# A change to a kernel

A Trainium2 kernel in raw Bass. Each change is traced through the code before it is run; then its result is given, and at the end why.

## The inputs

From the reference program:

~~~python
kernel_name = 'mk_xattn_seq_d2_seqx_r4_6e86c1'
~~~

The reference program's inputs, by name, type and shape:

~~~text
x: float32 [8, 256, 256]
ctx_1024: float32 [8, 256, 256]
mask_Bx1xSxS2_bk0: bool [8, 1, 256, 256]
mask_Bx1xSxS2_bf1: bool [8, 1, 256, 256]
mask_BxSxS2_ik1: int32 [8, 256, 256]
L0_xattn_sWq: float32 [256, 256]
L0_xattn_sbq: float32 [256]
L0_xattn_sWk: float32 [256, 256]
L0_xattn_sbk: float32 [256]
L0_xattn_sWv: float32 [256, 256]
L0_xattn_sbv: float32 [256]
L0_xattn_sWo: float32 [256, 256]
L0_xattn_sbo: float32 [256]
L0_xattn_cWq: float32 [256, 256]
L0_xattn_cbq: float32 [256]
L0_xattn_cWk: float32 [256, 256]
L0_xattn_cbk: float32 [256]
L0_xattn_cWv: float32 [256, 256]
L0_xattn_cbv: float32 [256]
L0_xattn_cWo: float32 [256, 256]
L0_xattn_cbo: float32 [256]
L0_xattn_W1: float32 [256, 1024]
L0_xattn_b1: float32 [1024]
L0_xattn_W2: float32 [1024, 256]
L0_xattn_b2: float32 [256]
L1_xattn_W_Q: float32 [256, 256]
L1_xattn_W_K: float32 [256, 256]
L1_xattn_W_V: float32 [256, 256]
L1_xattn_W_O: float32 [256, 256]
L1_xattn_gamma: float32 [256]
L1_xattn_beta: float32 [256]
~~~

## The kernel

This version passes the check below. Parts that the changes do not touch are left out, as marked.

~~~python
from contextlib import ExitStack
import numpy as np
import concourse.bass as bass
from concourse import mybir
P = 128
BATCH, TOKENS, WIDTH, HEADS, HIDDEN = 8, 256, 256, 16, 1024
HEAD = WIDTH // HEADS
STAGES = 3
UNITS = STAGES * BATCH
# ... lines 10 to 35 stand in the diff
ALL_BLOCKED = TOKENS * BLOCKED
HUGE = 3.0e38
EPS = 1e-5
NEWTON = 3
NEWTON_OPS = 4 * NEWTON
# ... lines 41 to 47 left out
AXIS = mybir.AxisListType
# ... lines 49 to 52 left out
        self.u_min = 2 * n_min + p
        self.stage = self.u_min // BATCH
        self.valid = 0 <= self.u_min < UNITS
        self.batch = self.u - BATCH * self.stage
def reached(eng, sem, unit, per, count, back=0):
    least = per * (unit.u_min - back) + count
    if unit.u_min - back >= 0 and least > 0:
        eng.wait_ge(sem, unit.u * per + (count - per * back))
def landed(eng, sem, unit, per, back=0, count=None):
    if unit.u_min - 2 * back >= 0:
        eng.wait_ge(sem[unit.p], (unit.n - back) * per + (per if count is None else count))
def previous(unit):
    return Unit(unit.n - (1 - unit.p), (unit.u_min - 1) // 2, 1 - unit.p)
def apart(eng, sem):
    eng.sem_inc(sem, 1)
# ... lines 68 to 85 left out
def run_steps(eng, body, before=None):
    for run, (first, end) in enumerate(steps()):
        if before and run in before:
            before[run]()
        def two_steps(i):
            for par in range(2):
                def at(ahead):
                    o = par + ahead
                    return Unit(i + o // 2, first + o // 2, o % 2)
                body(*[at(ahead) for ahead in AHEAD])
        if end - first == 1:
            two_steps(first)
        else:
            with eng.Fori(first, end) as i:
                two_steps(i)
# ... lines 101 to 111 stand in the diff
        def sb(name, shape, dt=F32):
            return ctx.enter_context(nc.sbuf_tensor(name, shape, dt))
        def sem(name):
            return ctx.enter_context(nc.semaphore(name))
        def sem2(name):
            return [sem(f"{name}{p}") for p in range(2)]
        def two(name, shape, dt=F32):
            return [sb(f"{name}{p}", shape, dt) for p in range(2)]
        w = [{c: sb(f"w{c}{s}", [P, 2, HALVES, WIDTH], F32R) for c in "qkv"} for s in range(2)]
# ... lines 121 to 124 left out
        cols = sb("cols", [P, 2, 4, HALVES])
        zero_col = sb("zero_col", [P, HALVES])
        b1 = sb("b1", [P, HIDDEN // P])
        b2 = sb("b2", [P, HALVES])
        gamma = sb("gamma", [P, WIDTH])
# ... lines 130 to 138 stand in the diff
        xkv_parts = sb("xkv_parts", [P, 2, HALVES, TOKENS], F32R)
        raw32 = sb("raw32", [P, 2, HALVES, TOKENS], I32)
        raw_words = raw32[:, :, :, 0:TOKENS // 4]
        raw8 = raw32[:].bitcast(U8)[:, :, :, 0:TOKENS]
# ... lines 143 to 156 stand in the diff
        probs = sb("probs", [P, BLOCKS, BLOCK_SLOTS, HALVES * TOKENS])
        bias_c = two("bias_c", [P, HALVES, TOKENS], BF16)
        v_c = two("v_c", [P, HALVES, HEADS, 32])
        sums = sb("sums", [P, GROUPS, TOKENS])
        rcp = sb("rcp", [P, HALVES, HEADS])
        res = two("res", [P, HALVES, TOKENS])
# ... lines 163 to 173 left out
        ps_a = bank("ps_a")
        ps_s = [bank(f"ps_s{i}") for i in range(2)]
        ps_t = [bank(f"ps_t{i}") for i in range(2)]
        ps_o = bank("ps_o")
# ... lines 178 to 189 stand in the diff
        res_ready, stored = sem2("res_ready"), sem2("stored")
        count_mm, q_mm, k_mm, v_mm = sem("count_mm"), sem("q_mm"), sem("k_mm"), sem("v_mm")
        m_turned, s_mm, t_mm, pv_mm = sem("m_turned"), sem("s_mm"), sem("t_mm"), sem("pv_mm")
        sums_turned, ctx_turned, o_mm = sem("sums_turned"), sem("ctx_turned"), sem("o_mm")
# ... lines 194 to 200 stand in the diff
        d_done, ln_stats, ln_aggr, ln_gamma, ln_out = (
# ... lines 202 to 208 stand in the diff
                return zero_col
            return cols[:, stage, "qkvo".index(which)]
# ... lines 211 to 221 left out
        def _(sp):
# ... lines 223 to 235 left out
            def load_mask(e):
# ... lines 237 to 239 left out
                raw = raw32 if e.stage == 2 else raw_words
                for o in range(2):
                    sp.dma_start(raw[:, o], t[f"mask{e.stage}"][e.batch, o].rearrange("(t p) q -> p t q", p=P)
                                 ).then_inc(mask_ready[e.p], 16)
# ... lines 244 to 262 stand in the diff
                apart(sp, sp_passed)
                x_in = t["x"][d.batch] if d.stage == 0 else x_wait[d.u]
                sp.dma_start(res[d.p][:], feat(x_in)).then_inc(res_ready[d.p], 16)
# ... lines 266 to 294 left out
            sp.dma_start(cols[:], t["cols"]).then_inc(cols_in, 16)
            run_steps(sp, step)
            for p in range(2):
                sp.wait_ge(stored[p], 16 * UNITS // 2)
        @block.tensor
        def _(pe):
# ... lines 301 to 416 stand in the diff
            def turn_ctx(d):
                reached(pe, normed, d, 2, 2)
                for f in range(HALVES):
                    for q in range(HALVES):
                        last = nc.tensor.transpose(ps_d[0][:, f * TOKENS + q * P:f * TOKENS + (q + 1) * P],
                                                   ctx_tok[:, q, f * P:(f + 1) * P], ident[:])
                last.then_inc(ctx_turned, 1)
# ... lines 424 to 443 left out
            def hidden(d, m2):
                if m2 == 0 and d.u_min == BATCH:
                    pe.wait_ge(ffn_in, 32)
                if m2 == 0:
                    pe.wait_ge(y_set, (d.batch + 1) * 2)
                elif m2 > 1:
                    pe.wait_ge(relu_done, d.batch * 8 + 2 * (m2 - 1))
                for m in range(2):
                    for k in range(HALVES):
                        o = (2 * m2 + m) * P
# ... lines 454 to 508 stand in the diff
            run_steps(pe, step, {1: lambda: pe.wait_ge(wo_in, 16), 4: all_of_late})
        @block.vector
# ... lines 511 to 525 stand in the diff
                reached(dve, q_lo, a, 1, 1, back=1)
                apart(dve, dve_passed)
                reached(dve, q_mm, a, 1, 1)
                for m in range(HALVES):
                    nc.vector.scalar_tensor_tensor(out=qf[:, m], in0=ps_a[:, m * TOKENS:(m + 1) * TOKENS],
                                                   scalar=col(a.stage, "q")[:, m:m + 1], in1=some[:],
                                                   op0=ALU.add, op1=ALU.mult).then_inc(q_out, 1)
            def row_max(b, slot):
                reached(dve, s_mm, b, HEADS, slot + 1)
# ... lines 535 to 551 stand in the diff
                nc.vector.tensor_tensor(mx_parts[:, :, :, 1], mx[c.p][:, :, j], mx_parts[:, :, :, 0].bitcast(F32),
                                        ALU.subtract).then_inc(max_lo, 1)
            def normalise(d, q):
                reached(dve, sums_turned, d, HALVES, q + 1)
                reached(dve, normed, d, 2, 2, back=1)
                nc.vector.reciprocal(rcp[:, q], ps_d[q][:].rearrange("p (s c) -> p s c", c=32)[:, :, HEAD]
                                     ).then_inc(rcp_set, 1)
                reached(dve, ctx_turned, d, 1, 1, back=1)
                reached(dve, rcp_set, d, 2, q + 1)
                of = ps_d[q][:].rearrange("p (s c) -> p s c", c=32)[:, :, 0:HEAD]
                to = ctx_tok[:, q].rearrange("p (s r) -> p s r", r=HEAD)
                nc.vector.tensor_tensor(to, of, rcp[:, q, :, None].broadcast_to([P, HEADS, HEAD]),
                                        ALU.mult).then_inc(normed, 1)
# ... lines 565 to 619 left out
            def first_parts():
                for i, c in enumerate("qkv"):
                    dve.wait_ge(w_hi, i + 1)
# ... lines 623 to 631 stand in the diff
                for k in range(HEADS):
                    for j, of in ((0, b), (1, c)):
                        if of.valid and k == AT["dve_max_lo"][j]:
# ... lines 635 to 645 stand in the diff
                        residual(d)
                    if d.valid and d.stage == 2 and k == AT["dve_norm"]:
# ... lines 648 to 655 left out
            run_steps(dve, step, {4: lambda: dve.wait_ge(late_in, 16 * LATE)})
        @block.scalar
# ... lines 658 to 670 stand in the diff
                nc.scalar.copy(k_parts[:, 0], kf[:]).then_inc(k_hi, 1)
            def copied_before(a):
                if a.u_min >= 1:
                    for j in range(BLOCKS):
                        landed(act, stack_ready[j], previous(a), STACK_COPIES)
            def split_x(e):
                landed(act, in_ready, e, 32)
                reached(act, v_mm, e, 1, 1, back=1)
                if e.stage == 0:
                    nc.scalar.copy(xq_parts[:, 0], xq[:]).then_inc(x_hi, 2)
                else:
                    for x, parts in ((xq, xq_parts), (xkv, xkv_parts)):
                        nc.scalar.copy(parts[:, 0], x[:]).then_inc(x_hi, 1)
            def part_q(a):
# ... lines 685 to 696 stand in the diff
                nc.scalar.copy(mx_parts[:, :, :, 0], mx[c.p][:, :, j]).then_inc(max_hi, 1)
            def take_max(c, j):
                reached(act, m_turned, c, BLOCKS, j + 1)
# ... lines 700 to 704 left out
            def take_v(b):
                reached(act, v_mm, b, 1, 1)
                reached(act, pv_mm, b, BLOCKS, BLOCKS, back=2)
                nc.scalar.copy(v_c[b.p][:, :, :, 0:HEAD], ps_a[:].rearrange("p (m s r) -> p m s r", m=HALVES, r=HEAD)
                               ).then_inc(v_out, 1)
# ... lines 710 to 721 left out
            def take_ctx(d):
                reached(act, ctx_turned, d, 1, 1)
                reached(act, o_mm, d, 1, 1, back=1)
                for f in range(HALVES):
                    nc.scalar.activation(ctx_feat[:, f], ps_d[0][:, f * TOKENS:(f + 1) * TOKENS], ACT.Identity,
                                         bias=col(d.stage, "v")[:, f:f + 1]).then_inc(ctx_out, 1)
            def relu(d, m2):
                act.wait_ge(hid_mm, d.batch * 4 + (m2 + 1))
                for m in range(2):
                    nc.scalar.activation(hid[:, 2 * m2 + m], ps_d[m2 % 2][:, m * TOKENS:(m + 1) * TOKENS], ACT.Relu,
                                         bias=b1[:, 2 * m2 + m:2 * m2 + m + 1]).then_inc(relu_done, 1)
            def step(e, a, b, c, d):
# ... lines 734 to 770 stand in the diff
            act.dma_start(wo[0][:], feat(t["wo0"])).then_inc(wo_in, 16)
            act.wait_ge(const_set, CONSTS)
            nc.scalar.activation(mx[0][:, 0, 0, 0], zero_col[:, 0:1].broadcast_to([P, BLOCK_PAIRS]), ACT.Exp).then_inc(table_set, 1)
            act.wait_ge(table_set, 1)
# ... lines 775 to 777 left out
            def split_stage(s, which, landed_, count):
                def split():
                    act.wait_ge(landed_, 16 * count)
                    for c in which:
                        nc.scalar.copy(w[s % 2][c][:, 0], landing(s, c)).then_inc(w_hi, 1)
                return split
# ... lines 784 to 787 left out
            run_steps(act, step, {3: split_stage(1, "qkv", late_in, LATE), 4: load_ffn,
                                  6: split_stage(2, "q", last_in, 1), 7: split_stage(2, "kv", last_in, 3)})
        @block.gpsimd
        def _(pool):
            def lo_x(e):
                for i, (x, parts) in enumerate(((xq, xq_parts), (xkv, xkv_parts))[0:1 if e.stage == 0 else 2]):
                    reached(pool, x_hi, e, 2, 2 if e.stage == 0 else i + 1)
                    nc.gpsimd.tensor_tensor(parts[:, 1], x[:], parts[:, 0].bitcast(F32), ALU.subtract
                                            ).then_inc(x_lo, 2 if e.stage == 0 else 1)
            def lo_q(a):
                reached(pool, q_hi, a, 1, 1)
                nc.gpsimd.tensor_tensor(q_parts[:, 1], qf[:], q_parts[:, 0].bitcast(F32), ALU.subtract
                                        ).then_inc(q_lo, 1)
            def lo_k(a):
                reached(pool, k_hi, a, 1, 1)
                nc.gpsimd.tensor_tensor(k_parts[:, 1], kf[:], k_parts[:, 0].bitcast(F32), ALU.subtract
                                        ).then_inc(k_lo, 1)
            def blocked(unit):
# ... lines 806 to 816 stand in the diff
                apart(pool, pool_passed)
                raw, is_ = blocked(a)
                nc.gpsimd.tensor_scalar(bias[a.p][:], raw[:, 1], is_, BLOCKED, ALU.is_equal, ALU.mult).then_inc(bias_set, 1)
            def hand_over(a):
# ... lines 821 to 827 stand in the diff
                    now, new = rstd[:, i % 2], rstd[:, (i + 1) % 2]
                    done = d.batch * NEWTON_OPS + 4 * i
                    nc.gpsimd.tensor_tensor(newton[:, 0], now, now, ALU.mult).then_inc(rstd_set, 1)
                    pool.wait_ge(rstd_set, done + 1)
                    nc.gpsimd.tensor_tensor(newton[:, 1], newton[:, 0], var_eps[:], ALU.mult).then_inc(rstd_set, 1)
# ... lines 833 to 839 left out
            def step(e, a, b, c, d):
                for k in range(HEADS):
                    if a.valid and k == AT["pool_bias"]:
                        set_bias(a)
                    if a.valid and k == AT["pool_lo_q"]:
                        lo_q(a)
                    if a.valid and k == AT["pool_lo_k"]:
# ... lines 847 to 874 stand in the diff
                    pool.wait_ge(w_hi, 3 * s + "qkv".index(c) + 1)
                    nc.gpsimd.tensor_tensor(part[:, 1], landing(s, c), part[:, 0].bitcast(F32), ALU.subtract
                                            ).then_inc(w_lo_late, 1)
# ... lines 878 to 890 left out
            def load_late():
# ... lines 892 to 895 left out
                for to, name in ((b1, "b1"), (b2, "b2")):
# ... lines 897 to 903 stand in the diff
    from concourse import bacc
    from concourse.bass_utils import run_bass_kernel_spmd
    a = {k: np.asarray(v) for k, v in inputs.items()}
# ... lines 907 to 909 left out
        return np.stack([np.swapaxes(mask, 1, 2), mask], axis=1)
# ... lines 911 to 915 left out
    ins = {
# ... lines 917 to 924 left out
        "cols": np.concatenate([columns(a[f"L0_xattn_{s}b{c}"][order[c]]) for s in "sc" for c in "qkvo"], axis=1
# ... lines 926 to 934 stand in the diff
    nc = bacc.Bacc("TRN2", target_bir_lowering=False, num_devices=1)
    arrays, tensors = {}, {}
    for name, v in ins.items():
# ... lines 938 to 943 left out
~~~

## The check

Each version is built for the chip and then run in the instruction-level simulator with its race detector on. The run must end, and the outputs must be finite and agree with the reference within bounds. A version can fail by a data race, a semaphore race, a deadlock, NaN or inf, wrong values, a read of memory that it has not written, or a refusal by the build. The simulator fills memory that was never written with NaN and refuses most reads of bytes that still belong to an earlier tile.

## Change 1, to the kernel above

~~~diff
--- before.py
+++ after.py
@@ -10,26 +10,25 @@
 HALVES = WIDTH // P
 PAIRS = HEADS // 2
 PARTS = 3
-HALF_ROWS = PARTS * HEAD
-STACK_ROWS = 2 * HALF_ROWS
-MAX_ROWS = STACK_ROWS + 4
+TILE = 64
+ROW_STEP = TILE // HEAD
+MAX_STEP = TILE // 2
+MAX_ROW = PARTS
 BLOCKS = 2
 BLOCK_PAIRS = PAIRS // BLOCKS
 BLOCK_SLOTS = HEADS // BLOCKS
-STACK_COPIES = 16 * 2 * PARTS
+STACK_COPIES = 16 * (2 * PARTS + 1)
 GROUPS = 4
-LAG = 14
+LAG = 15
 FIRST_T = HEADS - LAG
 AT = {
-    "pe_turn_sums": (3, 3), "dve_normalise": (3, 3), "pe_turn_ctx": 5, "act_take_ctx": 5,
-    "pe_project_out": ((7, 7), (6, 6), (6, 6)), "dve_residual": (8, 7), "dve_norm": 7, "pool_rstd": 9,
-    "dve_norm_out": (11, 14, 15), "pe_hidden": (9, 10, 10, 11), "act_relu": (9, 10, 10, 11),
-    "pe_ffn_out": (12, 13, 14, 14), "dve_ffn_residual": (14, 15),
-    "act_max_hi": (8, 0), "dve_max_lo": (9, 1), "pe_turn_max": (10, 3), "act_take_max": (10, 3),
-    "pe_weigh": (8, 0), "act_take_sums": (9, 1),
-    "pool_bias": 1, "pool_hand_over": 14, "pool_bias_t": 14, "pe_count": 3, "dve_some": 3,
-    "pe_q": (4, 4), "dve_take_q": 4, "act_part_q": 5, "pool_lo_q": 6, "pe_k": (5, 5), "act_take_k": 6, "act_part_k": (7, 6, 6), "pool_lo_k": 8,
-    "act_k_first": (13, 4), "pe_v": (12, 13), "act_take_v": 1, "act_x_hi": 14, "pool_x_lo": 14,
+    "pe_weigh": (10, 10, 0, 2), "act_take_sums": (11, 2), "pe_count": 2, "dve_some": 2,
+    "act_max_hi": (8, 0), "dve_max_lo": (9, 1), "pe_turn_max": (10, 4), "act_take_max": (10, 4),
+    "pe_q": 4, "dve_take_q": 4, "act_part_q": 5, "pool_lo_q": 5, "pe_k": 6, "act_take_k": 6, "act_part_k": 7, "pool_lo_k": 8,
+    "pe_v": 14, "act_take_v": 2, "act_x_hi": 15, "pool_x_lo": 15, "pool_bias": 1, "pool_hand_over": 2, "pool_bias_a": 10,
+    "pe_turn_sums": (8, 4, 4), "dve_normalise": (8, 4, 4), "pe_turn_ctx": (10, 6, 6), "act_take_ctx": (10, 6, 6),
+    "pe_project_out": (12, 8, 8), "dve_residual": (12, 8), "dve_norm": 8, "pool_rstd": 9, "dve_norm_out": (12, 14, 15),
+    "pe_hidden": (10, 10, 12, 12), "act_relu": (10, 10, 12, 12), "dve_ffn_residual": (15, 15),
 }
 SCALE = HEAD ** -0.5
 BLOCKED = -2.0 ** 100
@@ -101,11 +100,13 @@
 def block_of(slot):
     return slot // BLOCK_SLOTS
 def pair_of(slot):
-    return slot % BLOCK_SLOTS // 4 * 2 + slot % 2
-def second(slot):
-    return slot // 2 % 2
+    return slot % BLOCK_SLOTS // 2
+def tile_of(slot):
+    return slot % 2
 def head_of(slot):
-    return block_of(slot) * BLOCK_SLOTS + second(slot) * BLOCK_PAIRS + pair_of(slot)
+    return block_of(slot) * BLOCK_SLOTS + tile_of(slot) * BLOCK_PAIRS + pair_of(slot)
+def of_tile(slot):
+    return slice(TILE * tile_of(slot), TILE * (tile_of(slot) + 1))
 def build(nc, t):
     ctx = ExitStack()
     with ctx:
@@ -130,9 +131,7 @@
         beta = sb("beta", [P, WIDTH])
         ident = sb("ident", [P, P])
         ones = sb("ones", [P, P], BF16)
-        sign = sb("sign", [P, 1])
-        only_first = sb("only_first", [STACK_ROWS, 1])
-        max_sign = sb("max_sign", [2 * 4 * BLOCK_PAIRS, TOKENS], F32R)
+        zero_rows = sb("zero_rows", [4 * BLOCK_PAIRS, TOKENS])
         xq = sb("xq", [P, HALVES, TOKENS])
         xkv = sb("xkv", [P, HALVES, TOKENS])
         xq_parts = sb("xq_parts", [P, 2, HALVES, TOKENS], F32R)
@@ -143,14 +142,13 @@
         some = sb("some", [P, TOKENS], BF16)
         bias = two("bias", [P, HALVES, TOKENS], BF16)
         ident16 = sb("ident16", [P, P], BF16)
-        bias_a = sb("bias_a", [P, HALVES, TOKENS], BF16)
+        bias_a = two("bias_a", [P, HALVES, TOKENS], BF16)
         qf = sb("qf", [P, HALVES, TOKENS])
         kf = sb("kf", [P, HALVES, TOKENS])
         q_parts = sb("q_parts", [P, 2, HALVES, TOKENS], F32R)
         k_parts = sb("k_parts", [P, 2, HALVES, TOKENS], F32R)
         q_stack = [two(f"q_stack_{j}_", [P, BLOCK_PAIRS, TOKENS], F32R) for j in range(BLOCKS)]
-        k_first = [two(f"k_first_{j}_", [P, BLOCK_PAIRS, TOKENS], F32R) for j in range(BLOCKS)]
-        k_second = [two(f"k_second_{j}_", [P, BLOCK_PAIRS, TOKENS], F32R) for j in range(BLOCKS)]
+        k_stack = [two(f"k_stack_{j}_", [P, BLOCK_PAIRS, TOKENS], F32R) for j in range(BLOCKS)]
         mx = two("mx", [P, HALVES, BLOCKS, 2, BLOCK_PAIRS])
         mx_parts = sb("mx_parts", [P, HALVES, 2, 2, BLOCK_PAIRS], F32R)
         m_rows = sb("m_rows", [4 * BLOCK_PAIRS, TOKENS], F32R)
@@ -178,12 +176,11 @@
         ps_d = [bank(f"ps_d{i}") for i in range(2)]
         x_wait = nc.dram_tensor("x_wait", [UNITS, WIDTH, TOKENS], F32).ap()
         first_in = {c: sem(f"first_in_{c}") for c in "qkv"}
-        cols_in, ident_in, signs_in, wo_in, sign_in, sign_set = (
-            sem("cols_in"), sem("ident_in"), sem("signs_in"), sem("wo_in"), sem("sign_in"), sem("sign_set"))
-        only_in, table_set = sem("only_in"), sem("table_set")
+        cols_in, ident_in, wo_in = sem("cols_in"), sem("ident_in"), sem("wo_in")
+        stacks_set, table_set = sem("stacks_set"), sem("table_set")
         late_in, last_in, ffn_in = sem("late_in"), sem("last_in"), sem("ffn_in")
         w_hi, w_lo_first, w_lo_late, x_hi, x_lo = sem("w_hi"), sem("w_lo_first"), sem("w_lo_late"), sem("x_hi"), sem("x_lo")
-        const_set, ident_set, k_cols_set = sem("const_set"), sem("ident_set"), sem("k_cols_set")
+        const_set, ident_set = sem("const_set"), sem("ident_set")
         in_ready, mask_ready = sem2("in_ready"), sem2("mask_ready")
         stack_ready = [sem2(f"stack_ready_{j}_") for j in range(BLOCKS)]
         m_ready = [sem2(f"m_ready_{j}_") for j in range(BLOCKS)]
@@ -194,7 +191,7 @@
         hid_mm, ffn_mm = sem("hid_mm"), sem("ffn_mm")
         bias_set, bias_a_set, some_set, handed = sem("bias_set"), sem("bias_a_set"), sem("some_set"), sem("handed")
         q_out, k_out, v_out = sem("q_out"), sem("k_out"), sem("v_out")
-        q_hi, k_hi, q_lo, k_lo, k_first_set = sem("q_hi"), sem("k_hi"), sem("q_lo"), sem("k_lo"), sem("k_first_set")
+        q_hi, k_hi, q_lo, k_lo = sem("q_hi"), sem("k_hi"), sem("q_lo"), sem("k_lo")
         max_set, max_hi, max_lo, m_out = sem("max_set"), sem("max_hi"), sem("max_lo"), sem("m_out")
         exp_done, sums_out, ctx_out, relu_done = sem("exp_done"), sem("sums_out"), sem("ctx_out"), sem("relu_done")
         rcp_set, normed, y_set, d_half_done = sem("rcp_set"), sem("normed"), sem("y_set"), sem("d_half_done")
@@ -202,7 +199,7 @@
             sem("d_done"), sem("ln_stats"), sem("ln_aggr"), sem("ln_gamma"), sem("ln_out"))
         dve_passed, act_passed, sp_passed = sem("dve_passed"), sem("act_passed"), sem("sp_passed")
         guess, rstd_set, pool_passed = sem("guess"), sem("rstd_set"), sem("pool_passed")
-        CONSTS, SIGNS = 6, 4 * BLOCKS
+        CONSTS, STACKS_SET = 4, 2 * 2 * BLOCKS + 1
         LATE = 3 + 2 + 2 + 2
         def col(stage, which):
             if stage == 2:
@@ -244,19 +241,23 @@
             def copy_stacks(a, j):
                 reached(sp, t_mm, a, HEADS, BLOCK_SLOTS * (j + 1), back=2)
                 apart(sp, sp_passed)
+                if a.u_min < 2:
+                    sp.wait_ge(stacks_set, STACKS_SET)
+                    apart(sp, sp_passed)
+                sp.dma_start(q_stack[j][a.p][MAX_ROW::MAX_STEP].bitcast(F32), zero_rows[:]).then_inc(stack_ready[j][a.p], 16)
                 for parts, stack, part, places, done in ((q_parts, q_stack, 0, (0, 1), q_hi), (q_parts, q_stack, 1, (2,), q_lo),
-                                                         (k_parts, k_second, 0, (0, 2), k_hi), (k_parts, k_second, 1, (1,), k_lo)):
+                                                         (k_parts, k_stack, 0, (0, 2), k_hi), (k_parts, k_stack, 1, (1,), k_lo)):
                     reached(sp, done, a, 1, 1)
                     apart(sp, sp_passed)
                     for c in places:
-                        sp.dma_start(stack[j][a.p][2 * HEAD * c:2 * HEAD * (c + 1)].bitcast(F32),
+                        sp.dma_start(stack[j][a.p][c::ROW_STEP].bitcast(F32),
                                      parts[:, part, j, :].bitcast(F32)).then_inc(stack_ready[j][a.p], 16)
             def copy_max(c, j):
                 reached(sp, m_out, c, BLOCKS, j + 1)
                 apart(sp, sp_passed)
                 reached(sp, t_mm, c, HEADS, BLOCK_SLOTS * (j + 1), back=2)
                 apart(sp, sp_passed)
-                sp.dma_start(q_stack[j][c.p][STACK_ROWS:MAX_ROWS].bitcast(F32),
+                sp.dma_start(q_stack[j][c.p][MAX_ROW::MAX_STEP].bitcast(F32),
                              m_rows[:].bitcast(F32)).then_inc(m_ready[j][c.p], 16)
             def load_res(d):
                 landed(sp, stored, d, 16, back=1)
@@ -301,116 +302,111 @@
             mm = nc.tensor.matmul
             def count_blocked(a, d):
                 reached(pe, bias_a_set, a, 1, 1)
-                reached(pe, k_out, a, HALVES, HALVES, back=1)
                 if d.valid:
-                    reached(pe, sums_out, d, BLOCKS, BLOCKS)
+                    reached(pe, d_done, d, 1, 1, back=1)
                 for k in range(HALVES):
-                    last = mm(ps_o[:, TOKENS:2 * TOKENS], ones[:], bias_a[:, k, :], start=(k == 0), stop=(k == HALVES - 1))
+                    last = mm(ps_d[0][:, TOKENS:2 * TOKENS], ones[:], bias_a[a.p][:, k, :], start=(k == 0), stop=(k == HALVES - 1))
                 last.then_inc(count_mm, 1)
             passes = [(k, left, right) for left, right in ((0, 0), (0, 1), (1, 0)) for k in range(HALVES)]
-            def project(to, stationary, moving, done, m):
-                for i, (k, left, right) in enumerate(passes):
-                    last = mm(to[:, m * TOKENS:(m + 1) * TOKENS], stationary[:, left, k, m * P:(m + 1) * P],
-                              moving[:, right, k, :], start=(i == 0), stop=(i == len(passes) - 1))
-                if m == HALVES - 1:
-                    last.then_inc(done, 1)
+            def project(to, stationary, moving, done):
+                for m in range(HALVES):
+                    for i, (k, left, right) in enumerate(passes):
+                        last = mm(to[:, m * TOKENS:(m + 1) * TOKENS], stationary[:, left, k, m * P:(m + 1) * P],
+                                  moving[:, right, k, :], start=(i == 0), stop=(i == len(passes) - 1))
+                last.then_inc(done, 1)
             def weights_ready(a, c):
                 if a.u_min % BATCH == 0:
                     pe.wait_ge(w_lo_late if a.stage else w_lo_first, 3 * max(a.stage - 1, 0) + "qkv".index(c) + 1)
-            def project_q(a, m):
-                if m == 0:
-                    weights_ready(a, "q")
-                    reached(pe, x_lo, a, 2, 1)
-                    reached(pe, v_out, a, 1, 1, back=1)
-                project(ps_a, w[a.stage % 2]["q"], xq_parts, q_mm, m)
-            def project_k(a, m):
-                if m == 0:
-                    weights_ready(a, "k")
-                    reached(pe, x_lo, a, 2, 2)
-                    reached(pe, some_set, a, 1, 1)
-                    reached(pe, m_out, a, BLOCKS, BLOCKS, back=2)
-                project(ps_o, w[a.stage % 2]["k"], xkv_parts if a.stage else xq_parts, k_mm, m)
-            def project_v(a, m):
-                if m == 0:
-                    weights_ready(a, "v")
-                    reached(pe, q_out, a, HALVES, HALVES)
-                    reached(pe, m_out, a, BLOCKS, 1, back=1)
-                project(ps_a, xkv_parts if a.stage else xq_parts, w[a.stage % 2]["v"], v_mm, m)
-            def scores(b, slot):
+            def project_q(a):
+                weights_ready(a, "q")
+                reached(pe, x_lo, a, 2, 1)
+                reached(pe, v_out, a, 1, 1, back=1)
+                project(ps_a, w[a.stage % 2]["q"], xq_parts, q_mm)
+            def project_k(a):
+                weights_ready(a, "k")
+                reached(pe, x_lo, a, 2, 2)
+                reached(pe, m_out, a, BLOCKS, BLOCKS, back=2)
+                project(ps_o, w[a.stage % 2]["k"], xkv_parts if a.stage else xq_parts, k_mm)
+            def project_v(a):
+                weights_ready(a, "v")
+                reached(pe, q_out, a, HALVES, HALVES)
+                reached(pe, m_out, a, BLOCKS, 1, back=1)
+                project(ps_a, xkv_parts if a.stage else xq_parts, w[a.stage % 2]["v"], v_mm)
+            def scores_ready(b, slot):
                 j = block_of(slot)
                 if slot % BLOCK_SLOTS == 0:
                     landed(pe, stack_ready[j], b, STACK_COPIES)
-                    reached(pe, k_first_set, b, BLOCKS, j + 1)
                 reached(pe, max_set, b, 2 * HEADS, 2 * slot - 2)
                 if slot < 2:
                     reached(pe, max_set, b, 2 * HEADS, 2 * HEADS + 2 * slot - 2, back=1)
-                k_stack = (k_second if second(slot) else k_first)[j][b.p]
-                for q in range(HALVES):
-                    last = mm(ps_s[slot % 2][:, q * TOKENS:(q + 1) * TOKENS],
-                              q_stack[j][b.p][0:STACK_ROWS, pair_of(slot), q * P:(q + 1) * P],
-                              k_stack[0:STACK_ROWS, pair_of(slot), :],
-                              start=(q == 0 and not second(slot)), stop=True, skip_group_check=True)
-                last.then_inc(s_mm, 1)
+            def scores(b, slot, q):
+                j, rows = block_of(slot), of_tile(slot)
+                last = mm(ps_s[slot % 2][:, q * TOKENS:(q + 1) * TOKENS],
+                          q_stack[j][b.p][rows, pair_of(slot), q * P:(q + 1) * P],
+                          k_stack[j][b.p][rows, pair_of(slot), :], start=(q == 0), stop=(q == HALVES - 1),
+                          skip_group_check=True, tile_position=(TILE * tile_of(slot), 0))
+                if q == HALVES - 1:
+                    last.then_inc(s_mm, 1)
             def turn_max(c, j, a):
+                to = ps_o if j else ps_a
                 reached(pe, max_lo, c, BLOCKS, j + 1)
-                to = ps_o if j else ps_a
                 if j == 0:
                     reached(pe, v_out, c, 1, 1)
                     if a.valid:
                         reached(pe, q_out, a, HALVES, HALVES)
                 else:
+                    reached(pe, k_out, c, HALVES, 2 * HALVES if c.u_min + 1 < UNITS else HALVES)
                     if c.u_min >= 1:
                         reached(pe, sums_out, previous(c), BLOCKS, BLOCKS)
-                    if c.u_min + 1 < UNITS:
-                        reached(pe, k_out, c, HALVES, 2 * HALVES)
                 if c.u_min == 0 and j == 0:
                     pe.wait_ge(ident_in, 16)
                 for q in range(HALVES):
                     last = nc.tensor.transpose(to[0:4 * BLOCK_PAIRS, q * P:(q + 1) * P],
                                                mx_parts[:, q].bitcast(F32).rearrange("p h c r -> p (h c r)"), ident[:])
                 last.then_inc(m_turned, 1)
-            def scores_less_max(c, slot):
-                j = block_of(slot)
+            def lay_bias(c, slot):
                 if slot == 0:
                     if c.u_min == 0:
-                        pe.wait_ge(signs_in, 16 * SIGNS)
                         pe.wait_ge(ident_set, 1)
                     reached(pe, handed, c, 1, 1)
-                if slot % BLOCK_SLOTS == 0:
+                reached(pe, exp_done, c, HEADS, slot - 1)
+                if slot < 2:
+                    reached(pe, exp_done, c, HEADS, HEADS + slot - 1, back=1)
+                mm(ps_t[slot % 2][:], ident16[:], bias_c[c.p][:].rearrange("p t q -> p (t q)"), start=True, stop=False,
+                   skip_group_check=True)
+            def scores_less_max(c, slot, k):
+                j, rows = block_of(slot), of_tile(slot)
+                if k == 0 and slot % BLOCK_SLOTS == 0:
                     landed(pe, m_ready[j], c, 16)
-                reached(pe, exp_done, c, HEADS, slot - 1)
-                if slot < 1:
-                    reached(pe, exp_done, c, HEADS, HEADS + slot - 1, back=1)
-                if not second(slot):
-                    mm(ps_t[slot % 2][:], ident16[:], bias_c[c.p][:].rearrange("p t q -> p (t q)"), start=True, stop=False,
-                       skip_group_check=True)
-                k_stack = (k_second if second(slot) else k_first)[j][c.p]
-                for k in range(HALVES):
-                    last = mm(ps_t[slot % 2][:, k * TOKENS:(k + 1) * TOKENS],
-                              k_stack[0:MAX_ROWS, pair_of(slot), k * P:(k + 1) * P],
-                              q_stack[j][c.p][0:MAX_ROWS, pair_of(slot), :], start=False, stop=(k == HALVES - 1),
-                              skip_group_check=True)
-                last.then_inc(t_mm, 1)
-            def weigh_values(c, j, ahead):
-                reached(pe, exp_done, c, HEADS, BLOCK_SLOTS * (j + 1))
-                if j == 0:
+                last = mm(ps_t[slot % 2][:, k * TOKENS:(k + 1) * TOKENS],
+                          k_stack[j][c.p][rows, pair_of(slot), k * P:(k + 1) * P],
+                          q_stack[j][c.p][rows, pair_of(slot), :], start=False, stop=(k == HALVES - 1),
+                          skip_group_check=True, tile_position=(TILE * tile_of(slot), 0))
+                if k == HALVES - 1:
+                    last.then_inc(t_mm, 1)
+            def weigh_values(c, quarter, ahead):
+                j, g = divmod(quarter, 2)
+                reached(pe, exp_done, c, HEADS, 4 * (quarter + 1))
+                if quarter == 0:
                     reached(pe, v_out, c, 1, 1)
                     reached(pe, m_out, c, BLOCKS, BLOCKS)
                     if ahead.valid:
                         reached(pe, k_out, ahead, HALVES, HALVES)
                 reached(pe, sums_out, c, BLOCKS, j)
-                for g in range(2):
-                    for k in range(HALVES):
-                        for i in range(4):
-                            last = mm(ps_o[32 * i:32 * i + 32, g * TOKENS:(g + 1) * TOKENS],
-                                      v_c[c.p][:, k, BLOCK_SLOTS * j + 4 * g + i, :],
-                                      probs[:, j, 4 * g + i, k * TOKENS:(k + 1) * TOKENS],
-                                      start=(k == 0), stop=(k == HALVES - 1), tile_position=(0, 32 * i))
-                last.then_inc(pv_mm, 1)
-            def turn_sums(d, q):
+                for k in range(HALVES):
+                    for i in range(4):
+                        last = mm(ps_o[32 * i:32 * i + 32, g * TOKENS:(g + 1) * TOKENS],
+                                  v_c[c.p][:, k, 4 * quarter + i, :],
+                                  probs[:, j, 4 * g + i, k * TOKENS:(k + 1) * TOKENS],
+                                  start=(k == 0), stop=(k == HALVES - 1), tile_position=(0, 32 * i))
+                if g == 1:
+                    last.then_inc(pv_mm, 1)
+            def turn_sums(d, q, a):
                 if q == 0:
                     reached(pe, sums_out, d, 2, 2)
                     reached(pe, d_done, d, 1, 1, back=1)
+                    if a.valid:
+                        reached(pe, some_set, a, 1, 1)
                 for g in range(GROUPS):
                     last = nc.tensor.transpose(ps_d[q][:, g * P:(g + 1) * P], sums[:, g, q * P:(q + 1) * P], ident[:])
                 last.then_inc(sums_turned, 1)
@@ -454,55 +450,59 @@
                         last = mm(ps_d[m2 % 2][:, m * TOKENS:(m + 1) * TOKENS], w1[:, k, o:o + P],
                                   res[d.p][:, k, :], start=(k == 0), stop=(k == HALVES - 1))
                 last.then_inc(hid_mm, 1)
-            def ffn_out(d, piece):
-                m, part = divmod(piece, 2)
-                if piece == 0:
-                    pe.wait_ge(relu_done, (d.batch + 1) * 8)
-                for k in range(4 * part, 4 * part + 4):
+            def ffn_out(d, m):
+                for k in range(HIDDEN // P):
+                    if m == 0 and k in (0, 6):
+                        pe.wait_ge(relu_done, d.batch * 8 + (6 if k == 0 else 8))
                     last = mm(ps_d[m][:, 0:TOKENS], w2[:, k, m * P:(m + 1) * P],
                               hid[:, k, :], start=(k == 0), stop=(k == HIDDEN // P - 1))
-                if part == 1:
-                    last.then_inc(ffn_mm, 1)
+                last.then_inc(ffn_mm, 1)
+            def turned(b, c, k):
+                return (c, k + FIRST_T) if k < LAG else (b, k - LAG)
             def step(e, a, b, c, d):
-                for k in range(HEADS):
-                    if d.valid and k == AT["pe_turn_ctx"]:
-                        turn_ctx(d)
+                for k in range(0, HEADS, 2):
                     if a.valid and k == AT["pe_count"]:
                         count_blocked(a, d)
                     for j, of in ((0, b), (1, c)):
                         if of.valid and k == AT["pe_turn_max"][j]:
                             turn_max(of, j, a)
-                    for q in range(HALVES):
-                        if d.valid and k == AT["pe_turn_sums"][q]:
-                            turn_sums(d, q)
-                    for m in range(HALVES):
-                        if a.valid and k == AT["pe_q"][m]:
-                            project_q(a, m)
-                    for m in range(HALVES):
-                        if a.valid and k == AT["pe_k"][m]:
-                            project_k(a, m)
-                    for m in range(HALVES):
-                        if a.valid and k == AT["pe_v"][m]:
-                            project_v(a, m)
-                    if b.valid:
-                        scores(b, k)
-                    if k < LAG and c.valid:
-                        scores_less_max(c, k + FIRST_T)
-                    if k >= LAG and b.valid:
-                        scores_less_max(b, k - LAG)
-                    for j, of in ((0, c), (1, d)):
-                        if of.valid and k == AT["pe_weigh"][j]:
-                            weigh_values(of, j, a)
-                    for m in range(HALVES):
-                        if d.valid and k == AT["pe_project_out"][d.stage][m]:
+                    if d.valid and k == AT["pe_turn_ctx"][d.stage]:
+                        turn_ctx(d)
+                    if a.valid and k == AT["pe_q"]:
+                        project_q(a)
+                    if d.valid and k == AT["pe_turn_sums"][d.stage]:
+                        for q in range(HALVES):
+                            turn_sums(d, q, a)
+                    if a.valid and k == AT["pe_k"]:
+                        project_k(a)
+                    if a.valid and k == AT["pe_v"]:
+                        project_v(a)
+                    for quarter, of in enumerate((c, c, d, d)):
+                        if of.valid and k == AT["pe_weigh"][quarter]:
+                            weigh_values(of, quarter, a)
+                    if d.valid and k == AT["pe_project_out"][d.stage]:
+                        for m in range(HALVES):
                             project_out(d, m)
                     if d.valid and d.stage == 1:
                         for m2 in range(4):
                             if k == AT["pe_hidden"][m2]:
                                 hidden(d, m2)
-                        for piece in range(4):
-                            if k == AT["pe_ffn_out"][piece]:
-                                ffn_out(d, piece)
+                        if k == HEADS - 2:
+                            for m in range(HALVES):
+                                ffn_out(d, m)
+                    for o in range(2):
+                        of, slot = turned(b, c, k + o)
+                        if of.valid:
+                            lay_bias(of, slot)
+                    for o in range(2):
+                        of, slot = turned(b, c, k + o)
+                        if b.valid:
+                            scores_ready(b, k + o)
+                        for i in range(HALVES):
+                            if b.valid:
+                                scores(b, k + o, i)
+                            if of.valid:
+                                scores_less_max(of, slot, i)
             def all_of_late():
                 pe.wait_ge(late_in, 16 * LATE)
             pe.wait_ge(const_set, CONSTS)
@@ -511,15 +511,17 @@
         def _(dve):
             nc.vector.memset(zero_col[:], 0.0).then_inc(const_set, 1)
             nc.vector.memset(ones[:], 1.0).then_inc(const_set, 1)
-            for half in range(2):
-                nc.vector.memset(sign[half * 64:(half + 1) * 64], 2.0 * half - 1.0).then_inc(const_set, 1)
             for p in range(2):
                 nc.vector.memset(v_c[p][:, :, :, HEAD:32], 1.0).then_inc(const_set, 1)
+            nc.vector.memset(zero_rows[:], 0.0).then_inc(stacks_set, 1)
+            for p in range(2):
+                for j in range(BLOCKS):
+                    nc.vector.memset(q_stack[j][p][:].bitcast(F32), 0.0).then_inc(stacks_set, 1)
+                    nc.vector.memset(k_stack[j][p][:].bitcast(F32), -1.0).then_inc(stacks_set, 1)
             def set_some(a):
                 reached(dve, count_mm, a, 1, 1)
-                reached(dve, m_out, a, BLOCKS, BLOCKS, back=2)
                 reached(dve, q_out, a, HALVES, HALVES, back=1)
-                nc.vector.tensor_scalar(some[:], ps_o[:, TOKENS:2 * TOKENS], ALL_BLOCKED, None, ALU.not_equal
+                nc.vector.tensor_scalar(some[:], ps_d[0][:, TOKENS:2 * TOKENS], ALL_BLOCKED, None, ALU.not_equal
                                         ).then_inc(some_set, 1)
             def take_q(a):
                 reached(dve, some_set, a, 1, 1)
@@ -535,17 +537,11 @@
                 if slot == 0:
                     reached(dve, bias_set, b, 1, 1)
                     reached(dve, max_lo, b, BLOCKS, BLOCKS, back=2)
-                place = (block_of(slot), second(slot), pair_of(slot))
                 apart(dve, dve_passed)
-                if second(slot):
-                    nc.vector.tensor_reduce(mx[b.p][:, :, place[0], place[1], place[2]],
-                                            ps_s[slot % 2][:].rearrange("p (t q) -> p t q", t=HALVES),
-                                            AXIS.X, ALU.max).then_inc(max_set, 2)
-                    return
                 for q in range(HALVES):
                     at = ps_s[slot % 2][:, q * TOKENS:(q + 1) * TOKENS]
                     nc.vector.tensor_tensor_reduce(at, at, bias[b.p][:, q], 1.0, -HUGE, ALU.add, ALU.max,
-                                                   mx[b.p][:, q, place[0], place[1], place[2]:place[2] + 1]
+                                                   mx[b.p][:, q, block_of(slot), tile_of(slot), pair_of(slot):pair_of(slot) + 1]
                                                    ).then_inc(max_set, 1)
             def set_max_lo(c, j):
                 reached(dve, max_hi, c, BLOCKS, j + 1)
@@ -623,9 +619,6 @@
                     nc.vector.tensor_tensor(w[0][c][:, 1], landing(0, c), w[0][c][:, 0].bitcast(F32), ALU.subtract
                                             ).then_inc(w_lo_first, 1)
                 dve.wait_ge(cols_in, 16)
-                dve.wait_ge(const_set, CONSTS)
-                nc.vector.tensor_scalar(cols[:, :, 1], cols[:, :, 1], sign[:, 0:1], None, ALU.mult
-                                        ).then_inc(k_cols_set, 1)
                 dve.wait_ge(ident_in, 16)
                 nc.vector.tensor_copy(ident16[:], ident[:]).then_inc(ident_set, 1)
             def step(e, a, b, c, d):
@@ -635,11 +628,11 @@
                             set_max_lo(of, j)
                     if a.valid and k == AT["dve_some"]:
                         set_some(a)
-                    for q in range(HALVES):
-                        if d.valid and k == AT["dve_normalise"][q]:
-                            normalise(d, q)
                     if a.valid and k == AT["dve_take_q"]:
                         take_q(a)
+                    if d.valid and k == AT["dve_normalise"][d.stage]:
+                        for q in range(HALVES):
+                            normalise(d, q)
                     if b.valid:
                         row_max(b, k)
                     if d.valid and d.stage < 2 and k == AT["dve_residual"][d.stage]:
@@ -658,13 +651,13 @@
         def _(act):
             def take_k(a):
                 if a.u_min == 0:
-                    act.wait_ge(k_cols_set, 1)
+                    act.wait_ge(cols_in, 16)
                 reached(act, k_lo, a, 1, 1, back=1)
                 apart(act, act_passed)
                 reached(act, k_mm, a, 1, 1)
                 for m in range(HALVES):
                     nc.scalar.activation(kf[:, m], ps_o[:, m * TOKENS:(m + 1) * TOKENS], ACT.Identity,
-                                         bias=col(a.stage, "k")[:, m:m + 1], scale=sign[:, 0:1]).then_inc(k_out, 1)
+                                         bias=col(a.stage, "k")[:, m:m + 1]).then_inc(k_out, 1)
             def part_k(a):
                 reached(act, k_out, a, HALVES, HALVES)
                 copied_before(a)
@@ -685,12 +678,6 @@
                 reached(act, q_out, a, HALVES, HALVES)
                 copied_before(a)
                 nc.scalar.copy(q_parts[:, 0], qf[:]).then_inc(q_hi, 1)
-            def set_k_first(b, j):
-                landed(act, stack_ready[j], b, STACK_COPIES)
-                if b.u_min == 0 and j == 0:
-                    act.wait_ge(only_in, 16)
-                nc.scalar.activation(k_first[j][b.p][0:STACK_ROWS], k_second[j][b.p][0:STACK_ROWS].bitcast(F32),
-                                     ACT.Copy, scale=only_first[:, 0:1]).then_inc(k_first_set, 1)
             def set_max_hi(c, j):
                 reached(act, max_set, c, 2 * HEADS, 2 * BLOCK_SLOTS * (j + 1))
                 reached(act, m_turned, c, BLOCKS, j)
@@ -734,37 +721,34 @@
                 for k in range(HEADS):
                     if d.valid and k == AT["act_take_sums"][1]:
                         take_sums(d, 1)
+                    if b.valid and k == AT["act_take_v"]:
+                        take_v(b)
                     for j, of in ((0, b), (1, c)):
                         if of.valid and k == AT["act_max_hi"][j]:
                             set_max_hi(of, j)
                     for j, of in ((0, b), (1, c)):
                         if of.valid and k == AT["act_take_max"][j]:
                             take_max(of, j)
-                    if d.valid and k == AT["act_take_ctx"]:
+                    if d.valid and k == AT["act_take_ctx"][d.stage]:
                         take_ctx(d)
+                    if d.valid and d.stage == 1:
+                        for m2 in range(4):
+                            if k == AT["act_relu"][m2]:
+                                relu(d, m2)
                     if k < LAG and c.valid:
                         exp(c, k + FIRST_T)
                     if k >= LAG and b.valid:
                         exp(b, k - LAG)
-                    if b.valid and k == AT["act_take_v"]:
-                        take_v(b)
-                    for j, of in ((0, a), (1, b)):
-                        if of.valid and k == AT["act_k_first"][j]:
-                            set_k_first(of, j)
                     if a.valid and k == AT["act_part_q"]:
                         part_q(a)
                     if a.valid and k == AT["act_take_k"]:
                         take_k(a)
-                    if a.valid and k == AT["act_part_k"][d.stage if d.valid else 0]:
+                    if a.valid and k == AT["act_part_k"]:
                         part_k(a)
                     if e.valid and k == AT["act_x_hi"]:
                         split_x(e)
                     if c.valid and k == AT["act_take_sums"][0]:
                         take_sums(c, 0)
-                    if d.valid and d.stage == 1:
-                        for m2 in range(4):
-                            if k == AT["act_relu"][m2]:
-                                relu(d, m2)
             for c in "qkv":
                 act.dma_start(landing(0, c), feat(t[f"w{c}0"])).then_inc(first_in[c], 16)
             act.dma_start(ident[:], t["ident"]).then_inc(ident_in, 16)
@@ -806,11 +790,11 @@
                 return (raw32, 1.0) if unit.stage == 2 else (raw8, 0.0)
             def set_bias_a(e):
                 landed(pool, mask_ready, e, 32)
-                reached(pool, count_mm, e, 1, 1, back=1)
-                reached(pool, handed, e, 1, 1, back=1)
+                reached(pool, count_mm, e, 1, 1, back=2)
+                reached(pool, handed, e, 1, 1, back=2)
                 apart(pool, pool_passed)
                 raw, is_ = blocked(e)
-                nc.gpsimd.tensor_scalar(bias_a[:], raw[:, 0], is_, BLOCKED, ALU.is_equal, ALU.mult).then_inc(bias_a_set, 1)
+                nc.gpsimd.tensor_scalar(bias_a[e.p][:], raw[:, 0], is_, BLOCKED, ALU.is_equal, ALU.mult).then_inc(bias_a_set, 1)
             def set_bias(a):
                 landed(pool, mask_ready, a, 32)
                 reached(pool, max_set, a, 2 * HEADS, 2 * HEADS, back=2)
@@ -821,7 +805,7 @@
                 reached(pool, bias_a_set, a, 1, 1)
                 reached(pool, t_mm, a, HEADS, HEADS, back=2)
                 apart(pool, pool_passed)
-                nc.gpsimd.tensor_copy(bias_c[a.p][:], bias_a[:]).then_inc(handed, 1)
+                nc.gpsimd.tensor_copy(bias_c[a.p][:], bias_a[a.p][:]).then_inc(handed, 1)
             def rstd_of(d):
                 pool.wait_ge(guess, (d.batch + 1) * 3)
                 for i in range(NEWTON):
@@ -847,28 +831,12 @@
                         lo_k(a)
                     if d.valid and d.stage == 2 and k == AT["pool_rstd"]:
                         rstd_of(d)
-                    if a.valid and k == AT["pool_hand_over"]:
-                        hand_over(a)
+                    if b.valid and k == AT["pool_hand_over"]:
+                        hand_over(b)
                     if e.valid and k == AT["pool_x_lo"]:
-                        if e.u_min == 0:
-                            lo_x(e)
-                            set_bias_a(e)
-                        else:
-                            set_bias_a(e)
-                            lo_x(e)
-            nc.gpsimd.dma_start(only_first[:], t["only_first"]).then_inc(only_in, 16)
-            nc.gpsimd.dma_start(res[0][0:2 * 4 * BLOCK_PAIRS, 0], t["max_sign"]).then_inc(sign_in, 16)
-            def set_signs():
-                pool.wait_ge(sign_in, 16)
-                nc.gpsimd.tensor_copy(max_sign[:], res[0][0:2 * 4 * BLOCK_PAIRS, 0]).then_inc(sign_set, 1)
-                pool.wait_ge(sign_set, 1)
-                apart(pool, pool_passed)
-                for p in range(2):
-                    for j in range(BLOCKS):
-                        for version, k_stack in enumerate((k_first, k_second)):
-                            rows = slice(version * 4 * BLOCK_PAIRS, (version + 1) * 4 * BLOCK_PAIRS)
-                            nc.gpsimd.dma_start(k_stack[j][p][STACK_ROWS:MAX_ROWS].bitcast(F32), max_sign[rows].bitcast(F32)
-                                                ).then_inc(signs_in, 16)
+                        lo_x(e)
+                    if e.valid and k == AT["pool_bias_a"]:
+                        set_bias_a(e)
             def split_stage(s, which):
                 for c in which:
                     part = w[s % 2][c]
@@ -897,7 +865,7 @@
                     nc.gpsimd.dma_start(to[:], t[name]).then_inc(late_in, 16)
                 for to, name in ((gamma, "gamma"), (beta, "beta")):
                     nc.gpsimd.dma_start(to[:], t[name].broadcast_to([P, WIDTH])).then_inc(late_in, 16)
-            run_steps(pool, step, {1: set_signs, 2: load_late, 3: lambda: split_stage(1, "qkv"), 5: last_q, 6: last_kv,
+            run_steps(pool, step, {2: load_late, 3: lambda: split_stage(1, "qkv"), 5: last_q, 6: last_kv,
                                    7: lambda: split_stage(2, "kv")})
 _OUT = ("out", (BATCH, TOKENS, WIDTH))
 def kernel(**inputs):
@@ -926,9 +894,6 @@
                                ).reshape(P, 2, 4, HALVES),
         "ident": np.eye(P, dtype=np.float32),
     }
-    sign = np.array([[-1.0, -1.0, 0.0, 0.0], [1.0, 1.0, -1.0, -1.0]], np.float32)
-    ins["max_sign"] = np.broadcast_to(sign[:, :, None, None], (2, 4, BLOCK_PAIRS, TOKENS)).reshape(-1, TOKENS)
-    ins["only_first"] = np.where(np.arange(STACK_ROWS) // HEAD % 2 == 0, -1.0, 0.0).astype(np.float32)[:, None]
     for c in "qkvo":
         for s, w in enumerate((a[f"L0_xattn_sW{c}"], a[f"L0_xattn_cW{c}"], a[f"L1_xattn_W_{c.upper()}"].T)):
             ins[f"w{c}{s}"] = w[by_slot] if c == "o" else w[:, order[c]]
~~~

### Trace

1. Hunks in order.
- Constants: `TILE`=64, `ROW_STEP`=4, `MAX_STEP`=32, `MAX_ROW`=3, `STACK_COPIES`=16*7, `LAG`=15, so `FIRST_T`=1; `AT` is rewritten.
- `tile_of` replaces `second`; pair and head maps change.
- `sign`, `only_first`, `max_sign`, `k_first` go; `zero_rows`, `k_stack` and a doubled `bias_a` come.
- Semaphores: `stacks_set` is new, the sign and `k_first` ones go; `CONSTS`=4, `STACKS_SET`=9.
- SP: `copy_stacks` waits on `stacks_set`, adds a zero DMA and writes strided rows; `copy_max` writes rows 3::32.
- PE: the count moves to `ps_d[0]`; projections are whole; scores use 64-row tiles; `lay_bias` is separate; weighing is in quarters; `ffn_out` waits at 6 and 8; k steps by 2.
- DVE: new memsets, and every slot takes the bias path in `row_max`.
- ACT: `take_k` loses its scale, `set_k_first` goes, the order shifts.
- Pool: `bias_a[e.p]` with back=2, hand-over for b at k=2, `set_signs` removed.
- Host: two inputs removed.

2. Stack layout. `stack[j][a.p][c::ROW_STEP]` for c=0 is rows 0,4,...,124: 32 rows of 4x256, matching a 128x256 source. Source partition 4r+pair lands in row c+4r, so r<16 falls in tile 0 and r>=16 in tile 1, which agrees with head j*8 + tile*4 + pair. The partition step is in dim 0 of a DMA; no engine instruction takes a strided partition. q places (0,1)/(2) and k places (0,2)/(1) give hi*hi, hi*lo and lo*hi.

3. Max rows. 3::32 gives 3, 35, 67, 99. The transposed order is `(h c r)`, so m_rows row = tile*8 + part*4 + pair, and four rows of four pairs give tile 0 hi, lo, then tile 1 hi, lo. k_stack holds -1 in rows 3::4, and q_stack holds 0 there except at the max rows. The second product is therefore s minus max_hi minus max_lo. Dropping the sign scale from k and its bias is consistent.

4. Who writes the unused rows? DVE writes `zero_rows` (1) and eight stack memsets, 9 in all, equal to `STACKS_SET`; SP waits for 9 before any DMA of units 0 and 1. PE is ordered after them through `stack_ready`. CONSTS: zero_col, ones and two v_c make 4.

5. Are old maxima still in q_stack when unit a's scores read all 64 rows? The DMA from `zero_rows` counts in `stack_ready`: 1+3+3 = 7 DMAs, 112, and PE waits for 112 per unit. It follows `t_mm` of a-2, so that unit's readers are done. `copy_max` for block j follows `m_out`, which follows eight row maxima, so no score read of the block is open.

6. Could the early zero DMA raise `stack_ready` beneath an older wait? It no longer waits for `q_hi(a)`. ACT's waits for unit a-2 sit in `copied_before(a-1)`, before `q_hi(a-1)` and `k_hi(a-1)`, both of which SP waited for in `copy_stacks(a-1)`. PE's waits precede `t_mm`. All are ordered.

7. Row tiles and banks. At even k, scores(b,k) uses tile k%2 into `ps_s[k%2]`, and the turned slot is k+1, the other tile, into `ps_t`. Each `ps_s` and `ps_t` bank receives score products from one row tile only, so score products of different row tiles never access one bank at the same time, as the Trainium skill's PSUM page requires. `lay_bias` uses all rows and is in PE program order. q=0 has start and clears the bank; q=1 overwrites cleared columns. `lay_bias` starts and both halves accumulate.

8. Bank reuse in `ps_t`. lay_bias(slot s) waits for s-1 exps, so slot s-2 is read. Slot 0 of unit 1 waits for 15 (slots 0..14 of unit 0); slot 1 waits for 16. At k=14, slots (c,15) and (b,0) need exps 13 and 14, which ACT issues at k=12 and 13. `ps_s` likewise: slot 0 needs 32u-2, slot 1 needs 32u.

9. Removed waits for `ps_o`. `project_k` lost `some_set`, and the count lost `k_out` back=1. For a=0 there is no earlier user. For a=1, does anything order project_k after take_k(0)? The `m_out` back=2 wait is skipped and turn_max(c,1) is invalid. But scores(b=0, slot 0) at k=0 waits for `stack_ready`, fed after `k_hi`, after `k_out`. That closes it. For a>=2, `m_out` of c serves.

10. Count in `ps_d[0]`. Before d is valid, the count of a=2 could overwrite what set_some(1) reads. project_v(1) at k=14 waited for `q_out(1)`, and take_q waits for `some_set`; ordered. With d valid, `d_done` of d-1 is awaited first, and turn_sums at k=4 or 8 waits for `some_set` of a before it writes the bank.

11. `ps_o` in quarters. At k=0 and k=2 of d, quarters 2 and 3 wait for `sums_out` of block 0 (ACT k=11). Nothing writes ps_o between them; turn_max(c,1) at k=4 waits for all of d's sums (ACT k=2). Quarter 1's start clears bits over finished data only. Quarter 0 at k=10 waits for `m_out(c)` and `k_out(a)`. Counts 4, 8, 12, 16 fit `exp_done`.

12. Deadlock over new places. All PE entries in `AT` are even. take_v(b) at ACT k=2 waits for `pv_mm` of d, from PE k=2, and PE first needs `v_out(b)` at k=4. Stage 1: out at 8, residual 8, hidden 10,10,12,12, relu in the same places before exp, ffn_out 14, residual 15; each consumer follows. hidden(2) and (3) wait for 2 and 4. Even if `copy_stacks(a,1)` precedes `copy_max(b,0)` on SP, `t_mm` of c reaches 16 at k=14 before less_max(b,0) waits. SP's order itself is in lines left out.

13. ffn_out m=0 waits for 6: hid 0..5 are written and `ps_d[0]` (m2=2) is read; at k=6 it waits for 8, so m=1 finds `ps_d[1]` free.

14. bias_a[e.p]: the count of e-2=b was the previous step, its hand-over is k=2 of this one, and the overwrite is at k=10 with both awaited. bias_c waits for `t_mm` of d, and lay_bias reads precede it.

15. Legality. K=64 at partitions 0 and 64 with tile_position (0,0) and (64,0) matches the operands' start. An fp32 memset through a bitcast into an F32R tensor is new; the Trainium skill does not say whether a build check objects. SBUF shrinks by about 16 KiB per partition with `k_first` gone.

16. Weighing: no fault followed. The riskiest access is the score read of all 64 rows including the max rows, closed by the seventh DMA in `STACK_COPIES` and the `t_mm` wait. The remaining doubt is the build's view of F32R producers and the unseen SP order. The forecast is a pass.

Verdict before the run: it passes the check (chance of passing: 77 in 100).

### Result

The version passed the check. It also gave the right result on a Trainium2 chip.

## Why change 1 passed

A near version deadlocked:

~~~text
DeadlockException: Deadlock detected!
simulate(): machine quiescent with 16 timeline(s) still parked — deadlock:
  Core 0: ACT waits for PE, PE waits for ACT.
  The program has branches, so an instruction said to be still to come may never run.
  Core 0: ACT is stuck at I-9576 (TensorCopy, kernel.py:693): pv_mm (Sem141) is 1 and must be >= 2. PE I-1917 (Matmult, kernel.py:398) would add 1, but comes 1
~~~

From that version to this one (the hunks that bear on the fault; 5 others are left out):

~~~diff
--- before.py
+++ after.py
@@ -23,8 +23,8 @@
 FIRST_T = HEADS - LAG
 AT = {
-    "pe_weigh": (10, 10, 0, 2), "act_take_sums": (11, 3), "pe_count": 2, "dve_some": 2,
+    "pe_weigh": (10, 10, 0, 2), "act_take_sums": (11, 2), "pe_count": 2, "dve_some": 2,
     "act_max_hi": (8, 0), "dve_max_lo": (9, 1), "pe_turn_max": (10, 4), "act_take_max": (10, 4),
     "pe_q": 4, "dve_take_q": 4, "act_part_q": 5, "pool_lo_q": 5, "pe_k": 6, "act_take_k": 6, "act_part_k": 7, "pool_lo_k": 8,
-    "pe_v": 14, "act_take_v": 0, "act_x_hi": 15, "pool_x_lo": 15, "pool_bias": 1, "pool_hand_over": 2, "pool_bias_a": 10,
+    "pe_v": 14, "act_take_v": 2, "act_x_hi": 15, "pool_x_lo": 15, "pool_bias": 1, "pool_hand_over": 2, "pool_bias_a": 10,
     "pe_turn_sums": (8, 4, 4), "dve_normalise": (8, 4, 4), "pe_turn_ctx": (10, 6, 6), "act_take_ctx": (10, 6, 6),
     "pe_project_out": (12, 8, 8), "dve_residual": (12, 8), "dve_norm": 8, "pool_rstd": 9, "dve_norm_out": (12, 14, 15),
@@ -301,9 +301,10 @@
         def _(pe):
             mm = nc.tensor.matmul
-            def count_blocked(a):
+            def count_blocked(a, d):
                 reached(pe, bias_a_set, a, 1, 1)
-                reached(pe, v_out, a, 1, 1, back=1)
+                if d.valid:
+                    reached(pe, d_done, d, 1, 1, back=1)
                 for k in range(HALVES):
-                    last = mm(ps_a[:, TOKENS:2 * TOKENS], ones[:], bias_a[a.p][:, k, :], start=(k == 0), stop=(k == HALVES - 1))
+                    last = mm(ps_d[0][:, TOKENS:2 * TOKENS], ones[:], bias_a[a.p][:, k, :], start=(k == 0), stop=(k == HALVES - 1))
                 last.then_inc(count_mm, 1)
             passes = [(k, left, right) for left, right in ((0, 0), (0, 1), (1, 0)) for k in range(HALVES)]
@@ -461,5 +463,5 @@
                 for k in range(0, HEADS, 2):
                     if a.valid and k == AT["pe_count"]:
-                        count_blocked(a)
+                        count_blocked(a, d)
                     for j, of in ((0, b), (1, c)):
                         if of.valid and k == AT["pe_turn_max"][j]:
@@ -520,5 +522,5 @@
                 reached(dve, count_mm, a, 1, 1)
                 reached(dve, q_out, a, HALVES, HALVES, back=1)
-                nc.vector.tensor_scalar(some[:], ps_a[:, TOKENS:2 * TOKENS], ALL_BLOCKED, None, ALU.not_equal
+                nc.vector.tensor_scalar(some[:], ps_d[0][:, TOKENS:2 * TOKENS], ALL_BLOCKED, None, ALU.not_equal
                                         ).then_inc(some_set, 1)
             def take_q(a):
~~~

The place most likely to break is the handshake between `take_v(b)` on ACT and PE at k=2. `take_v(b)` waits `reached(act, pv_mm, b, BLOCKS, BLOCKS, back=2)`, so it needs quarter 3 of d, which PE issues at k=2. PE runs `count_blocked` earlier in that same trip.

In the near version the count went to `ps_a` and waited `reached(pe, v_out, a, 1, 1, back=1)`, that is, for `take_v(b)` itself. Each engine then waited on the other. The message fits: ACT is stuck with `pv_mm` at 1, needing 2, and a PE Matmult still to come would add it. With b unit 2 and d unit 0 the wait is exactly 2. The message prints no function names, so `take_v` and the last product of quarter 3 are likely readings.

Here the count goes to `ps_d[0]` and waits `reached(pe, d_done, d, 1, 1, back=1)`, which rests on the previous step's work. PE's first wait for `v_out` of b is in `project_q` at k=4, after the weighing. Moving `act_take_v` from 0 to 2 alone would not have cut the cycle (not run). The shared bank stays safe because `turn_sums` waits `some_set` of a before writing it. The deciding rule, that in-order engines must not wait in a cycle, comes from the code and the message.

The trace in hindsight. The forecast was right. Step 12 decided it: `take_v(b)` needs `pv_mm` of d from PE k=2, and PE first needs `v_out(b)` at k=4, which is the pair that the near version closed into a cycle. Step 10 supplied the other half, the orders around `ps_d[0]`.

Step 2's agreement of rows with heads rests on the host's column order, which is left out; step 12 says itself that SP's order is left out. The pass settles both for this check, and also step 15's doubt about the fp32 memset through a bitcast into an F32R tensor, which the build accepted. The chip run also gave the right result with the 64-row tiles.

To carry over. When a count or other small product moves to another PSUM bank or another place in an engine's order, list the waits that guard that bank, and check that none needs an instruction on another engine which itself waits for work issued later on this engine.
